# A change to a kernel

A Trainium2 kernel in raw Bass. Each change is traced through the code before it is run; then its result is given, and at the end why.

## The inputs

The reference program's inputs, by name, type and shape:

~~~text
x: float32 [4, 512, 256]
ctx_1024: float32 [4, 512, 256]
mask_1x1xSxS2_bf1: bool [1, 1, 512, 512]
mask_BxSxS2_ik1: int32 [4, 512, 512]
mask_BxS2_bf0: bool [4, 512]
L0_attn_w_q: float32 [16, 16, 16]
L0_attn_w_k: float32 [16, 16, 16]
L0_attn_w_v: float32 [16, 16, 16]
L0_xattn_Wv: float32 [16, 16]
L0_xattn_Wk: float32 [16, 16]
L0_xattn_Wq: float32 [16, 16]
L0_xattn_Wo: float32 [256, 256]
L0_xattn_bo: float32 [256]
L0_ffn_sim_matrix: float32 [256, 16]
L0_ffn_gates: float32 [16]
L0_ffn_q_proj: float32 [16, 256, 64]
L0_ffn_k_proj: float32 [16, 256, 64]
L0_ffn_v_proj: float32 [16, 256, 64]
L0_ffn_o_proj: float32 [16, 64, 256]
L1_attn_Wq: float32 [256, 256]
L1_attn_Wkv: float32 [512, 256]
L1_attn_Wo: float32 [256, 256]
L1_xattn_Wq: float32 [256, 256]
L1_xattn_bq: float32 [256]
L1_xattn_Wk: float32 [256, 256]
L1_xattn_bk: float32 [256]
L1_xattn_Wv: float32 [256, 256]
L1_xattn_bv: float32 [256]
L1_xattn_Wo: float32 [256, 256]
L1_xattn_bo: float32 [256]
L1_ffn_W_fc: float32 [1024, 256]
L1_ffn_ln_w: float32 [1024]
L1_ffn_ln_b: float32 [1024]
L1_ffn_W_proj: float32 [256, 1024]
L2_attn_Wqkv: float32 [256, 768]
L2_attn_bqkv: float32 [768]
L2_attn_gamma_q: float32 [256]
L2_attn_beta_q: float32 [256]
L2_attn_gamma_k: float32 [256]
L2_attn_beta_k: float32 [256]
L2_attn_Wo: float32 [256, 256]
L2_attn_bo: float32 [256]
L2_xattn_Wq: float32 [1024, 256]
L2_xattn_bq: float32 [1024]
L2_xattn_Wk: float32 [1024, 256]
L2_xattn_bk: float32 [1024]
L2_xattn_Wv: float32 [1024, 256]
L2_xattn_bv: float32 [1024]
L2_xattn_Wo: float32 [256, 1024]
L2_xattn_bo: float32 [256]
L2_ffn_rms_w: float32 [256]
L2_ffn_gate_w: float32 [8, 256]
L2_ffn_W1: float32 [8, 256, 1024]
L2_ffn_b1: float32 [8, 1024]
L2_ffn_W2: float32 [8, 1024, 256]
L2_ffn_b2: float32 [8, 256]
L3_attn_Wqkv: float32 [256, 768]
L3_attn_Wout: float32 [256, 256]
L3_attn_bout: float32 [256]
L3_xattn_W: float32 [256, 256]
L3_xattn_b: float32 [256]
L3_xattn_D: float32 [1, 256]
L3_ffn_hasher_w: float32 [32, 256]
L3_ffn_keys: float32 [64, 32]
L3_ffn_values_down: float32 [64, 256, 32]
L3_ffn_values_up: float32 [64, 32, 256]
L3_ffn_scale: float32 [1]
~~~

## The kernel

This version passes the check below. Parts that the changes do not touch are left out, as marked.

~~~python
from contextlib import ExitStack, contextmanager
import concourse.bass as bass
import numpy as np
from concourse import mybir
F32 = mybir.dt.float32
BF16 = mybir.dt.bfloat16
F32R = mybir.dt.float32r
I32 = mybir.dt.int32
U32 = mybir.dt.uint32
U8 = mybir.dt.uint8
ALU = mybir.AluOpType
ACT = mybir.ActivationFunctionType
AX = mybir.AxisListType
B, T, D, P = 4, 512, 256, 128
# ... lines 15 to 17 left out
PAIRS = H // 2
# ... lines 19 to 21 left out
DK = 64
F = 1024
EXPERTS, HIDDEN_CHUNKS = 8, F // P
MIX, MIXD = 16, 64
SLOTS, SLOTD = 64, 32
# ... lines 27 to 33 left out
WIDTHS = {
# ... lines 35 to 49 left out
    "L3_ffn": [("hash", 64), ("keys", 64), ("down", 4096), ("up", 4096), ("spread", 2048), ("scale", 1)],
# ... lines 51 to 55 left out
TILES = B * T // P + EXPERTS - 1
HALF_TILES = (TILES + 1) // 2
# ... lines 58 to 64 left out
    return sum(width for _, width in WIDTHS[name])
# ... lines 66 to 75 left out
        for _ in range(products):
# ... lines 77 to 90 left out
class Product:
    def __init__(self, engine, rows, cols, mms, out, finish, split=None):
        self.engine, self.rows, self.cols, self.mms = engine, rows, cols, mms
# ... lines 94 to 100 left out
def finished(eng, p, ps):
    src = ps[0:p.rows, 0:p.cols]
# ... lines 103 to 125 left out
def products(net, table, name="products"):
    owner = [p.engine for p in table]
    with net.block() as (block, sem):
        product_done, act_done, dve_done = sem("product"), sem("finished"), sem("finished")
        @block.tensor
        def _(pe):
            for n, p in enumerate(table):
# ... lines 133 to 136 left out
                for where, lhsT, rhs, start, stop, turn in p.mms:
                    dst = bank[0:p.rows, where] if where is not None else bank[0:p.rows, 0:p.cols]
# ... lines 139 to 159 left out
def cols_out(engine, w, width, src, m, out, finish=COPY, rows=P, n=T, bias=None):
    chunks = src.shape[1]
    terms = [(w[:, k * width + m:k * width + m + rows], src[:, k, :]) for k in range(chunks)]
    return Product(engine, rows, n, summed(terms), out, finish)
# ... lines 164 to 557 left out
def stack_parts(net, jobs, qs, ks, v, values, vbias, rope=None):
    v_engine = ["dve" if vbias is not None else alternate(t) for t in range(NT)]
    square = jobs[0][2] is not None
    outputs = 2 * PAIRS
    by_act = [m % 2 or m // 2 % 2 == 0 for m in range(outputs)]
    by_dve = [m % 2 or m // 2 % 2 == 1 for m in range(outputs)]
    halves = [slice(j * STACK, (j + 1) * STACK) for j in range(2)]
    with ExitStack() as ctx:
# ... lines 566 to 569 left out
        with net.block() as (block, sem):
# ... lines 571 to 577 left out
            def _(pe):
# ... lines 579 to 595 left out
                for m in range(outputs):
# ... lines 597 to 627 left out
            def _(act):
# ... lines 629 to 639 left out
                for m in range(outputs):
# ... lines 641 to 648 left out
            def _(dve):
# ... lines 650 to 665 left out
                for m in range(outputs):
# ... lines 667 to 713 left out
def add_output(net, x, src, chunks, rows, w):
    table = []
    for t in range(NT):
        terms = [(src[0:rows, c, t * P:(t + 1) * P], w[0:rows, c * D:(c + 1) * D]) for c in range(chunks)]
# ... lines 718 to 1112 left out
def L2_xattn(net, W, x, xn, xc, cc, raw_mask, mask_loaded, room, **_):
    with ExitStack() as ctx:
# ... lines 1115 to 1121 left out
        low, up = slice(0, DK), slice(DK, P)
        products_of_heads = ROUND
        for r in range(H // ROUND):
            first = r * ROUND
            with net.block() as (block, sem):
# ... lines 1127 to 1129 left out
                def _(pool):
                    for j, extra in enumerate((up, low)):
                        pool.memset(qb[extra, j:ROUND:2, :].bitcast(F32), 0.0).then_inc(zeroed, 1)
                    pool.wait_ge(zeroed, 2)
                    if r == 0:
                        for j, extra in enumerate((up, low)):
                            pool.memset(kb[extra, j:ROUND:2, :].bitcast(F32), 0.0).then_inc(extra_zeroed, 1)
                        pool.wait_ge(extra_zeroed, 2)
                        for j, extra in enumerate((up, low)):
# ... lines 1139 to 1161 left out
                def _(act):
                    for n in range(products_of_heads):
# ... lines 1164 to 1166 left out
                        for j, (own, other) in enumerate(((low, up), (up, low))):
# ... lines 1168 to 1173 left out
                def _(dve):
                    for n in range(products_of_heads):
# ... lines 1176 to 1178 left out
                        for j, (own, other) in enumerate(((low, up), (up, low))):
# ... lines 1180 to 1195 left out
            many_heads(net, lambda h: [(ka[:, h, :], qa[:, h, :]), (kb[:, h, :], qb[:, h, :])],
                       lambda i: (qb[:, i, :], low if i % 2 else up), lambda kt, u: v[:, kt, u, :], DK,
# ... lines 1198 to 1202 left out
def L2_ffn(net, W, x, xn, xc, xr_d, route_d, b, **_):
    with ExitStack() as ctx:
# ... lines 1205 to 1209 left out
        with net.block() as (block, sem):
            step, mean_done, root_done, rows_done = sem("step"), sem("mean square"), sem("1/root"), sem("rows")
# ... lines 1212 to 1263 left out
                sp.wait_ge(net.routed, 32)
def place_tokens(net, pos, weight, tiles_of, one_hot, rms, gates_d, xr_d, xs_d):
    cols = B * NT
    with ExitStack() as ctx:
        sb = lambda name, shape, dt=F32: net.sbuf(name, shape, dt, ctx=ctx)
        rows, routes = sb("rows", [P, cols, D]), sb("routes", [P, B, 2, NT])
        hot, spot = sb("hot", [P, cols, EXPERTS]), sb("spot", [P, cols, EXPERTS])
        counts, tiles, ends, starts = (sb(name, [P, EXPERTS]) for name in ("counts", "tiles", "ends", "starts"))
        steps, over = sb("steps", [P, cols]), sb("over", [P, EXPERTS, cols])
        posf, past, tilef = sb("posf", [P, cols]), sb("past", [P, TILES, EXPERTS]), sb("tilef", [P, TILES])
        with net.block() as (block, sem):
            step, hot_done, ranks_done, loaded = sem("step"), sem("one-hot"), sem("ranks and counts"), sem("routes")
            rows_loaded, pos_done = sem("rows"), sem("positions")
            @block.sync
            def _(sp):
                sp.dma_start(routes[:, :, :, :], gates_d.rearrange("b p i t -> p b i t")).then_inc(loaded, 16)
                sp.dma_start(rows[:, :, :], xr_d.rearrange("b (t p) d -> p (b t) d", p=P)).then_inc(rows_loaded, 16)
            @block.tensor
            def _(pe):
                pe.wait_ge(hot_done, 1)
                flat = hot[:, :, :].rearrange("p t e -> p (t e)")
                pe.matmul(net.psum[:, 0, 0:P], net.ones_pp, flat, start=True, stop=True)
                for t in range(cols - 1):
                    pe.matmul(net.psum[:, 1, (t + 1) * EXPERTS:P].rearrange("p (t e) -> p t e", e=EXPERTS), net.ones_pp,
                              hot[:, t, :].unsqueeze(1).broadcast_to([P, cols - 1 - t, EXPERTS]), start=t == 0,
                              stop=False, skip_group_check=True)
                mm = pe.matmul(net.psum[:, 1, 0:P], net.earlier, flat, start=False, stop=True, skip_group_check=True)
                mm.then_inc(ranks_done, 1)
                net.keep_warm(pe, 2 * WARM_ROUTER)
            @block.vector
            def _(dve):
                n = 0
                def then(ins):
                    nonlocal n
                    n += 1
                    ins.then_inc(step, 1)
                    dve.wait_ge(step, n)
                dve.wait_ge(loaded, 16)
                dve.tensor_copy(weight[:, :].rearrange("p (b t) -> p b t", b=B), routes[:, :, 1, :])
                dve.tensor_tensor(hot[:, :, :].rearrange("p (b t) e -> p b t e", b=B),
                                  net.iota[:, 0:EXPERTS].unsqueeze(1).unsqueeze(1).broadcast_to([P, B, NT, EXPERTS]),
                                  routes[:, :, 0, :].unsqueeze(3).broadcast_to([P, B, NT, EXPERTS]), ALU.is_equal).then_inc(hot_done, 1)
                then(dve.tensor_scalar(steps[:, :], net.iota[:, 0:cols], float(P), None, ALU.mult))
                dve.wait_ge(ranks_done, 1)
                then(dve.tensor_reduce(counts[:, :], net.psum[:, 0, 0:P].rearrange("p (t e) -> p e t", e=EXPERTS), AX.X, ALU.add))
                then(dve.tensor_tensor(over[:, :, :], counts[:, :].unsqueeze(2).broadcast_to([P, EXPERTS, cols]),
                                       steps[:, :].unsqueeze(1).broadcast_to([P, EXPERTS, cols]), ALU.is_gt))
                then(dve.tensor_reduce(tiles[:, :], over[:, :, :], AX.X, ALU.add))
                then(dve.tensor_copy(ends[:, :], tiles[:, :]))
                for e in range(1, EXPERTS):
                    then(dve.tensor_tensor(ends[:, e:e + 1], ends[:, e:e + 1], ends[:, e - 1:e], ALU.add))
                then(dve.tensor_tensor(starts[:, :], ends[:, :], tiles[:, :], ALU.subtract))
                then(dve.tensor_scalar(starts[:, :], starts[:, :], float(P), None, ALU.mult))
                then(dve.tensor_tensor(spot[:, :, :], net.psum[:, 1, 0:P].rearrange("p (t e) -> p t e", e=EXPERTS),
                                       starts[:, :].unsqueeze(1).broadcast_to([P, cols, EXPERTS]), ALU.add))
                then(dve.tensor_tensor(spot[:, :, :], spot[:, :, :], hot[:, :, :], ALU.mult))
                then(dve.tensor_reduce(posf[:, :], spot[:, :, :], AX.X, ALU.add))
                dve.tensor_copy(pos[:, :], posf[:, :]).then_inc(pos_done, 1)
                then(dve.tensor_tensor(past[:, :, :], ends[:, :].unsqueeze(1).broadcast_to([P, TILES, EXPERTS]),
                                       net.iota[:, 0:TILES].unsqueeze(2).broadcast_to([P, TILES, EXPERTS]), ALU.is_le))
                then(dve.tensor_reduce(tilef[:, :], past[:, :, :], AX.X, ALU.add))
                then(dve.tensor_scalar(tilef[:, :], tilef[:, :], EXPERTS - 1.0, None, ALU.min))
                dve.tensor_copy(tiles_of[:, :], tilef[:, :])
                dve.tensor_scalar(one_hot[:, :, :], tilef[:, :].unsqueeze(2).broadcast_to([P, TILES, P]), net.expert_rows, None,
                                  ALU.is_equal)
            @block.gpsimd
            def _(pool):
                pool.wait_ge(pos_done, 1)
                pool.wait_ge(rows_loaded, 16)
                for c in range(cols):
                    pool.indirect_dma_start(out=xs_d[:, :], out_offset=bass.IndirectOffsetOnAxis(ap=pos[:, c:c + 1], axis=0),
                                            in_=rows[:, c, :], in_offset=None).then_inc(net.scattered, 16)
                pool.wait_ge(net.scattered, 16 * cols)
def expert_tiles(net, rms, tiles_of, one_hot, up_w, down_w, w1, w2, bias_d, xs_d, ys_d):
    with ExitStack() as ctx:
        sb = lambda name, shape, dt=F32: net.sbuf(name, shape, dt, ctx=ctx)
        rows = sb("sorted_rows", [P, TILES, D])
        bias, bias_parts = sb("bias", [P, F + D]), sb("bias_parts", [P, F + D], F32R)
        xt = sb("tokens_c", [P, 2, NC, P])
        h, ht = sb("h", [P, 2, F]), sb("hidden_c", [P, 2, HIDDEN_CHUNKS, P])
# ... lines 1344 to 1350 stand in the diff
            flipped, ht_done_a, ht_done_d = sem("a half of hidden transposed"), sem("copied by ScalarE"), sem("copied by VectorE")
            y_done, y_read = sem("down"), sem("output copied")
# ... lines 1353 to 1363 stand in the diff
                def share(n):
                    first, last = shares[n]
# ... lines 1366 to 1384 stand in the diff
                    for n, (first, last) in enumerate(shares):
                        if i == first:
                            pe.wait_ge(rows_loaded[n], 16)
                    if i >= 1:
                        pe.wait_ge(xt_done, NC * i)
                    for c in range(NC):
                        mm = pe.transpose(net.psum[:, 7, c * P:(c + 1) * P], rows[:, i, c * P:(c + 1) * P], net.ident)
                    mm.then_inc(turned_done, 1)
                def up(i, half):
                    if half == 0:
                        pe.wait_ge(xt_done, NC * (i + 1))
                        pe.wait_ge(net.up_loaded[i % 2], 16 * (i // 2 + 1))
                    if i >= 2:
                        pe.wait_ge(silu_done, 2 * (i - 2) + half + 1)
                    bank = net.psum[:, 2 * (i % 2) + half, :]
                    at = half * BANK
                    pe.matmul(bank, one_hot[:, i, :], bias_parts[:, at:at + BANK], start=True, stop=False)
                    for c in range(NC):
                        mm = pe.matmul(bank, xt[:, i % 2, c, :], up_w[i % 2][:, c * F + at:c * F + at + BANK], start=False, stop=c == NC - 1)
                    mm.then_inc(up_done, 1)
                def flip(i):
                    for half in range(2):
                        pe.wait_ge(silu_done, 2 * i + half + 1)
                        if i:
                            pe.wait_ge(ht_done_d if half else ht_done_a, i)
                        for f in range(4):
                            at = (4 * half + f) * P
                            mm = pe.transpose(net.psum[:, 4 + half, f * P:(f + 1) * P], h[:, i % 2, at:at + P], net.ident)
                        mm.then_inc(flipped, 1)
                def down(i):
                    pe.wait_ge(net.down_loaded[i % 2], 16 * (i // 2 + 1))
                    if i:
                        pe.wait_ge(y_read, i)
                    bank = net.psum[:, 6, 0:D]
                    pe.matmul(bank, one_hot[:, i, :], bias_parts[:, F:F + D], start=True, stop=False)
                    for f in range(HIDDEN_CHUNKS):
                        if f % 4 == 0:
                            pe.wait_ge(ht_done_d if f else ht_done_a, i + 1)
                        mm = pe.matmul(bank, ht[:, i % 2, f, :], down_w[i % 2][:, f * D:(f + 1) * D], start=False,
                                       stop=f == HIDDEN_CHUNKS - 1)
                    mm.then_inc(y_done, 1)
                turn(0)
                pe.wait_ge(low_done, 1)
                up(0, 0)
                turn(1)
                up(0, 1)
                for i in range(TILES):
                    if i + 1 < TILES:
                        up(i + 1, 0)
                    flip(i)
                    if i + 2 < TILES:
                        turn(i + 2)
                    if i + 1 < TILES:
                        up(i + 1, 1)
                    down(i)
            @block.scalar
            def _(act):
                act.wait_ge(bias_loaded, 16)
                act.activation(bias_parts[:, :], bias[:, :], ACT.Copy).then_inc(high_done, 1)
                def silu(i, half):
                    act.wait_ge(up_done, 2 * i + half + 1)
                    if i >= 2:
# ... lines 1447 to 1452 stand in the diff
                    if i + 1 < TILES:
                        silu(i + 1, 0)
                    act.wait_ge(flipped, 2 * i + 1)
                    if i >= 2:
                        act.wait_ge(y_done, i - 1)
                    act.activation(ht[:, i % 2, 0:4, :], net.psum[:, 4, :].rearrange("p (f n) -> p f n", f=4), ACT.Copy)\
# ... lines 1459 to 1464 stand in the diff
                dve.tensor_tensor(bias_parts[32:64, :], bias[32:64, :], bias_parts[32:64, :].bitcast(F32), ALU.subtract).then_inc(low_done, 1)
                def scale(i):
                    dve.wait_ge(turned_done, i + 1)
                    if i >= 2:
                        dve.wait_ge(up_done, 2 * (i - 1))
                    for c in range(NC):
                        dve.tensor_scalar(xt[:, i % 2, c, :], net.psum[:, 7, c * P:(c + 1) * P], rms[:, c:c + 1], None, ALU.mult)\
                           .then_inc(xt_done, 1)
                scale(0)
                scale(1)
                for i in range(TILES):
                    dve.wait_ge(flipped, 2 * i + 2)
                    if i >= 2:
                        dve.wait_ge(y_done, i - 1)
                    dve.tensor_copy(ht[:, i % 2, 4:8, :], net.psum[:, 5, :].rearrange("p (f n) -> p f n", f=4)).then_inc(ht_done_d, 1)
                    if i + 2 < TILES:
# ... lines 1481 to 1487 stand in the diff
    with ExitStack() as ctx:
        mine, all_x = net.sbuf("expert_rows", [P, cols, D], ctx=ctx), net.sbuf("all_x", [P, cols, D], ctx=ctx)
        with net.block() as (block, sem):
            x_loaded, added, stored = sem("x"), sem("added to x"), sem("x stored")
            @block.gpsimd
            def _(pool):
                for c in range(cols):
                    pool.indirect_dma_start(out=mine[:, c, :], out_offset=None, in_=ys_d[:, :],
                                            in_offset=bass.IndirectOffsetOnAxis(ap=pos[:, c:c + 1], axis=0)).then_inc(net.fetched[c // NT], 16)
            @block.vector
            def _(dve):
                dve.wait_ge(x_loaded, 16)
                for c in range(cols):
                    if c % NT == 0:
                        dve.wait_ge(net.fetched[c // NT], 16 * NT)
                    dve.scalar_tensor_tensor(out=all_x[:, c, :], in0=mine[:, c, :], scalar=weight[:, c:c + 1], in1=all_x[:, c, :],
                                             op0=ALU.mult, op1=ALU.add).then_inc(added, 1)
            @block.sync
            def _(sp):
                sp.dma_start(all_x[:, :, :], x_mid.rearrange("b (t p) d -> p (b t) d", p=P)).then_inc(x_loaded, 16)
                for n in range(B):
                    sp.wait_ge(added, NT * (n + 1))
                    sp.dma_start(x_late[n].rearrange("(t p) d -> p t d", p=P), all_x[:, n * NT:(n + 1) * NT, :]).then_inc(stored, 16)
                    if n == B - 1:
                        sp.dma_start(x_late[B].rearrange("(t p) d -> p t d", p=P), all_x[:, n * NT:(n + 1) * NT, :]).then_inc(stored, 16)
                sp.wait_ge(stored, 16 * (B + 1))
                for signal, to, source in then_fetch:
                    sp.dma_start(to, source).then_inc(signal, 16)
def L3_attn(net, W, x, xn, xc, **_):
    def jobs(j, c):
        w, wr = (W["wk"], W["wkr"]) if j else (W["wq"], W["wqr"])
        return chunk_terms(w, xc, c), chunk_terms(wr, xc, c), None
    narrow_attention(net, W, x, xc, xc, HD ** -0.5, True, None, jobs=jobs, rope=(W["cos"], W["sin"]))
def L3_xattn(net, W, x, xn, xc, ct, cc, kmask, b, **_):
    with ExitStack() as ctx:
        sb = lambda name, shape, dt=F32: net.sbuf(name, shape, dt, ctx=ctx)
        q, k = sb("q", [P, NC, T]), sb("k", [P, NC, T])
        raw, keep, gone = sb("raw", [P, T // 4], I32), sb("keep", [P, T]), sb("gone", [P, T])
        table = []
        for c in range(NC):
            table.append(cols_out("act", W["w"], D, xc, c * P, q[:, c, :], ("act", ACT.Relu, W["b"][:, c:c + 1], 1.0)))
            table.append(cols_out("dve", W["w"], D, cc, c * P, k[:, c, :], ("scalar", W["b"][:, c:c + 1], 0.0, ALU.add, ALU.max)))
        products(net, table)
        with net.block() as (block, sem):
            loaded = sem("mask")
            @block.sync
            def _(sp):
                sp.dma_start(raw[:, :], kmask[b].partition_broadcast(P)).then_inc(loaded, 16)
            @block.vector
            def _(dve):
                for c in range(NC):
                    dve.tensor_scalar(k[:, c, :], k[:, c, :], W["d"][:, c:c + 1], None, ALU.mult)
                dve.wait_ge(loaded, 16)
                dve.tensor_scalar(keep[:, :], raw[:, :].bitcast(U8), 0, None, ALU.is_equal)
                dve.tensor_scalar(gone[:, :], raw[:, :].bitcast(U8), 0, MASKED, ALU.not_equal, ALU.mult)
        def finish(dve, t, ps, inverse):
            return dve.scalar_tensor_tensor(out=x[:, t, :], in0=ps, scalar=inverse, in1=x[:, t, :],
                                            op0=ALU.mult, op1=ALU.add)
        wide_attention(net, [q[:, c, :] for c in range(NC)], [k[:, c, :] for c in range(NC)],
                       lambda c: ct[:, c, :], D, False, finish, keep=keep[:, :], gone=gone[:, :])
def L3_ffn(net, W, x, xn, xc, **_):
    with ExitStack() as ctx:
        sb = lambda name, shape, dt=F32: net.sbuf(name, shape, dt, ctx=ctx)
        hc, sim = sb("hc", [SLOTD, 1, T]), sb("sim", [P, NT, SLOTS])
        top, index, indexf = sb("top", [P, NT, 8]), sb("index", [P, NT, 8], U32), sb("indexf", [P, NT, 8])
        e, tot, gate, hit = sb("e", [P, NT, 4]), sb("tot", [P, NT]), sb("gate", [P, NT, SLOTS]), sb("hit", [P, NT, SLOTS])
        parts, gate_c, spread = sb("parts", [P, NT, 2, SLOTS]), sb("gate_c", [P, T], F32R), sb("spread", [P, SLOTS * SLOTD], F32R)
        products(net, [Product("act", SLOTD, T, summed([(W["hash"][:, c * SLOTD:(c + 1) * SLOTD], xc[:, c, :]) for c in range(NC)]),
                               hc[:, 0, :], COPY)])
        products(net, [Product("act", P, SLOTS, summed([(hc[:, 0, t * P:(t + 1) * P], W["keys"][0:SLOTD, :])]), sim[:, t, :], COPY)
                       for t in range(NT)])
        with net.block() as (block, sem):
            step, shifted, exped, ready, turned_done = (sem("step"), sem("values - max"), sem("exp"), sem("gates"),
                                                        sem("gates transposed"))
            spread_done = sem("the matrix that spreads the gates")
            @block.vector
            def _(dve):
                n = 0
                def then(ins):
                    nonlocal n
# ... lines 1568 to 1611 left out
        with net.block() as (block, sem):
            down_done, spread_done, silu_done, weighed = sem("down product"), sem("gates spread"), sem("silu"), sem("weighed")
            @block.tensor
            def _(pe):
                for n in range(chunks):
                    if n >= 2:
                        pe.wait_ge(weighed, n - 1)
                    for c in range(NC):
                        at = c * SLOTS * SLOTD + n * P
                        mm = pe.matmul(net.psum[:, n % 2, :], W["down"][:, at:at + P], xc[:, c, :], start=c == 0, stop=c == 1)
# ... lines 1622 to 1638 left out
        for t in range(NT):
            terms = [(proj[:, c, t * P:(t + 1) * P], W["up"][:, c * D:(c + 1) * D]) for c in range(chunks)]
# ... lines 1641 to 1644 left out
def decoder(nc, x_d, ctx_d, mask_d, mask_t_d, kmask_d, w1_d, w2_d, bias_d, earlier_d, consts_d, select_d, packs_d, ternary_d, kept_d, out_d,
            batches=B):
    with ExitStack() as ctx:
# ... lines 1648 to 1676 left out
        x_loaded, ctx_loaded = (ctx.enter_context(nc.semaphore(name)) for name in ("x_loaded", "context_loaded"))
# ... lines 1678 to 1683 left out
        with net.block() as (block, sem):
            loaded_consts, w_loaded = sem("constants"), sem("L1_ffn's weights")
            raw_select = arenas[1][:, -16 * P:].rearrange("p (i m) -> p i m", m=P)
            cleared, blank_stored = sem("zeros"), sem("zeros stored")
            zeros = room[:, HALF_TILES * D:2 * HALF_TILES * D].rearrange("p (i d) -> p i d", d=D)
            sorted_tiles = kept_d["sorted"].rearrange("(i p) d -> p i d", p=P)
# ... lines 1690 to 1693 left out
            def _(sp):
# ... lines 1695 to 1701 left out
                for at in (0, HALF_TILES):
                    n = min(HALF_TILES, TILES - at)
# ... lines 1704 to 1715 left out
        def change_batch(to=None, source=None):
            output = source is xn
            with net.block() as (block, sem):
                out_ready, turned_done = sem("output copied"), sem("context transposed")
                stored = sem("output stored")
                @block.sync
                def _(sp):
                    if output:
                        sp.wait_ge(out_ready, 1)
                    if to is not None:
                        sp.dma_start(to, source[:, :, :] if output else source).then_inc(stored, 16)
                        sp.wait_ge(stored, 16)
# ... lines 1728 to 1752 left out
        def run_layers(sublayers, x_from, x_to):
            blocks_start = net.turn
            with nc.Fori(0, batches) as b:
                clear_loads()
                for s, name in enumerate(sublayers):
# ... lines 1758 to 1769 left out
                    with ExitStack() as around:
# ... lines 1771 to 1775 left out
                        BODIES[name](net, W, x=x, xn=xn, xc=xc, ct=ct, cc=cc, raw_mask=raw_mask, mask_loaded=mask_loaded, room=room,
                                     kmask=kmask_d, xr_d=kept_d["rows"], route_d=kept_d["routes"], b=b, parts=parts)
# ... lines 1778 to 1784 left out
        with ExitStack() as phase:
            pos, weight = net.sbuf("pos", [P, B * NT], U32, ctx=phase), net.sbuf("weight", [P, B * NT], ctx=phase)
            tiles_of, one_hot = net.sbuf("tiles_of", [P, TILES], I32, ctx=phase), net.sbuf("one_hot", [P, TILES, P], F32R, ctx=phase)
# ... lines 1788 to 1799 left out
            place_tokens(net, pos, weight, tiles_of, one_hot, rms, kept_d["routes"], kept_d["rows"], kept_d["sorted"])
            expert_tiles(net, rms, tiles_of, one_hot, up_w, down_w, w1_d, w2_d, bias_d, kept_d["sorted"], kept_d["answers"])
# ... lines 1802 to 1807 left out
def on_rows(a, rows=P):
# ... lines 1809 to 1829 left out
def pack(i):
# ... lines 1831 to 1845 left out
    packs = {
# ... lines 1847 to 1873 left out
        "L3_ffn": dict(hash=by_chunk(i["L3_ffn_hasher_w"].T), keys=on_rows(i["L3_ffn_keys"].T),
                       down=by_chunk(i["L3_ffn_values_down"].transpose(1, 0, 2).reshape(D, SLOTS * SLOTD)),
                       up=by_chunk(i["L3_ffn_values_up"].reshape(SLOTS * SLOTD, D)), spread=spread,
# ... lines 1877 to 1884 left out
def constants():
# ... lines 1886 to 1897 left out
    expert_rows[0:EXPERTS, 0] = expert_rows[32:32 + EXPERTS, 0] = np.arange(EXPERTS)
# ... lines 1899 to 1907 left out
    for which, places in enumerate(((0, 2), (1,), (0, 1), (2,))):
# ... lines 1909 to 1914 left out
def expert_biases(b1, b2):
    out = np.zeros((P, F + D), np.float32)
    out[0:EXPERTS] = out[32:32 + EXPERTS] = np.concatenate([b1, b2], 1)
# ... lines 1918 to 1931 left out
def kernel(**inputs):
# ... lines 1933 to 1942 left out
    kept = {name: nc.dram_tensor(name, shape, F32, kind="Internal").ap() for name, shape in
            (("x_mid", (B, T, D)), ("x_late", (B + 1, T, D)), ("rows", (B, T, D)), ("routes", (B, P, 2, NT)),
             ("sorted", (TILES * P, D)), ("answers", (TILES * P, D)))}
# ... lines 1946 to 1949 left out
~~~

## The check

Each version is built for the chip and then run in the instruction-level simulator with its race detector on. The run must end, and the outputs must be finite and agree with the reference within bounds. A version can fail by a data race, a semaphore race, a deadlock, NaN or inf, wrong values, a read of memory that it has not written, or a refusal by the build. The simulator fills memory that was never written with NaN and refuses most reads of bytes that still belong to an earlier tile.

## Change 1, to the kernel above

~~~diff
--- before.py
+++ after.py
@@ -1344,7 +1344,7 @@
         y = sb("y", [P, 2, D])
         shares = [(i, min(i + 6, TILES)) for i in range(0, TILES, 6)]
         with net.block() as (block, sem):
-            rows_loaded, bias_loaded, stored = [sem("sorted rows") for _ in shares], sem("biases"), sem("outputs stored")
+            rows_loaded, bias_loaded, stored = [sem("sorted rows") for _ in shares], sem("biases"), [sem("outputs stored") for _ in range(2)]
             high_done, low_done = sem("high part of the biases"), sem("low part of the biases")
             turned_done, xt_done = sem("tokens transposed"), sem("tokens scaled")
             up_done, silu_done = sem("a half of up"), sem("silu of a half")
@@ -1353,11 +1353,13 @@
             @block.sync
             def _(sp):
                 sp.dma_start(bias[:, :], bias_d).then_inc(bias_loaded, 16)
-                def weights(i):
+                def up(i):
                     e = sp.value_load(tiles_of[0:1, i:i + 1], min_val=0, max_val=EXPERTS - 1)
                     if i >= 2:
                         sp.wait_ge(up_done, 2 * (i - 1))
                     sp.dma_start(up_w[i % 2], w1[e]).then_inc(net.up_loaded[i % 2], 16)
+                def down(i):
+                    e = sp.value_load(tiles_of[0:1, i:i + 1], min_val=0, max_val=EXPERTS - 1)
                     if i >= 2:
                         sp.wait_ge(y_done, i - 1)
                     sp.dma_start(down_w[i % 2], w2[e]).then_inc(net.down_loaded[i % 2], 16)
@@ -1366,19 +1368,19 @@
                     sp.dma_start(rows[:, first:last, :], xs_d[first * P:last * P, :].rearrange("(i p) d -> p i d", p=P))\
                       .then_inc(rows_loaded[n], 16)
                 share(0)
-                weights(0)
-                weights(1)
+                up(0)
+                down(0)
+                up(1)
                 for n in range(1, len(shares)):
                     share(n)
-                for i in range(TILES):
-                    if i >= 2:
-                        weights(i)
-                    if i >= 1:
-                        sp.wait_ge(y_read, i)
-                        sp.dma_start(ys_d[(i - 1) * P:i * P, :], y[:, (i - 1) % 2, :]).then_inc(stored, 16)
-                sp.wait_ge(y_read, TILES)
-                sp.dma_start(ys_d[(TILES - 1) * P:TILES * P, :], y[:, (TILES - 1) % 2, :]).then_inc(stored, 16)
-                sp.wait_ge(stored, 16 * TILES)
+                down(1)
+                up(2)
+                for i in range(2, TILES):
+                    if i + 1 < TILES:
+                        up(i + 1)
+                    down(i)
+                for n in range(2):
+                    sp.wait_ge(stored[n], 16 * ((TILES + 1 - n) // 2))
             @block.tensor
             def _(pe):
                 def turn(i):
@@ -1447,6 +1449,9 @@
                         act.wait_ge(flipped, 2 * (i - 2) + half + 1)
                     act.activation(h[:, i % 2, half * BANK:(half + 1) * BANK], net.psum[:, 2 * (i % 2) + half, :], ACT.Silu)\
                        .then_inc(silu_done, 1)
+                def store(i):
+                    act.wait_ge(y_read, i + 1)
+                    act.dma_start(ys_d[i * P:(i + 1) * P, :], y[:, i % 2, :]).then_inc(stored[i % 2], 16)
                 silu(0, 0)
                 silu(0, 1)
                 for i in range(TILES):
@@ -1459,6 +1464,9 @@
                        .then_inc(ht_done_a, 1)
                     if i + 1 < TILES:
                         silu(i + 1, 1)
+                    if i:
+                        store(i - 1)
+                store(TILES - 1)
             @block.vector
             def _(dve):
                 dve.wait_ge(high_done, 1)
@@ -1481,7 +1489,7 @@
                         scale(i + 2)
                     dve.wait_ge(y_done, i + 1)
                     if i >= 2:
-                        dve.wait_ge(stored, 16 * (i - 1))
+                        dve.wait_ge(stored[i % 2], 16 * (i // 2))
                     dve.tensor_copy(y[:, i % 2, :], net.psum[:, 6, 0:D]).then_inc(y_read, 1)
 def return_tokens(net, pos, weight, ys_d, x_mid, x_late, then_fetch):
     cols = B * NT
~~~

### Trace

**Step 1. The hunks in order.**
- `stored` becomes a list of two semaphores.
- SP: `weights(i)` is split into `up(i)` and `down(i)`, each with its own `value_load`. They touch `up_w`, `down_w`, `net.up_loaded` and `net.down_loaded`.
- SP: the order becomes up 0, down 0, up 1, shares 1 to 3, down 1, up 2, then up(i+1) and down(i). The output stores leave SP, and the final wait covers both semaphores.
- ACT: `store(i)` is added. It waits on `y_read`, reads `y[:, i % 2, :]`, writes rows of `ys_d` and increments `stored[i % 2]`. It is called late in each trip after trip 0 and once after the loop.
- DVE: the wait before writing `y` becomes `stored[i % 2] >= 16 * (i // 2)`.

**Step 2. Sizes.** TILES = 4·512/128 + 7 = 23. The shares are (0,6), (6,12), (12,18), (18,23). The block takes one semaphore more, and no buffer grows. Repeated semaphore names already occur in `rows_loaded`. The local names `up` and `down` in SP's function are separate from those in PE's function.

**Step 3. Which weights are loaded, and how often?** Up runs for 0, 1, 2, then i+1 for i = 2..21, giving 3..22: 23 loads. Down runs for 0, 1, then 2..22: also 23. Even slots receive 12 loads and odd slots 11. PE waits for `16 * (i // 2 + 1)`: tile 0 needs 16, tile 2 needs 32 and tile 22 needs 192, on parity 0. Tile 21 needs 176 on parity 1. The counts match.

**Step 4. Can an early `up(i + 1)` overwrite weights in use?** Up 2 waits for `up_done >= 2`, which both halves of PE's tile 0 supply. Up 3 waits for 4, so both halves of tile 1 have finished reading `up_w[1]`. Up 22 waits for 42, so tile 20 is finished. The increment sits on the last matmul of each half, and PE completes matmuls in program order. PE has also passed its `up_loaded` wait for the old tile by then, so two loads never fill one semaphore together. Each reuse is closed by `sp.wait_ge(up_done, 2 * (i - 1))`.

**Step 5. And `down_w`?** Down 2 waits for `y_done >= 1`, down 3 for 2, down 22 for 21. Each shows that PE's down product for tile i−2 is complete. Down 0 and 1 are the first writes to their slots, as before. Moving down 1 behind the shares changes no bytes, and PE's down product 1 still waits for `down_loaded[1] >= 16`.

**Step 6. Does SP's new order block itself?** Up 2 waits for both up halves of tile 0. These need share 0 (which holds tiles 0 and 1), up weight 0, the biases and ScalarE/VectorE work; all the loads are issued earlier. Up 3 waits for `up_done` 4. PE reaches `up(1, 1)` in trip 0, before down product 0, with up weight 1 issued. Down 2 then waits for down product 0, whose weight was the third transfer issued. In a middle trip, i = 10, up 11 needs `up_done` 20, produced by `up(9, 1)` in PE's trip 8. Earlier PE work needs down weights only up to 7 and up weights up to 9, all issued. Down 10 needs `y_done` 9, the product of tile 8, whose weight is issued. In the last trip only down 22 remains, needing `y_done` 21 and thus down weight 20. SP makes progress throughout.

**Step 7. ACT's added wait.** Could ScalarE sit in `store` while PE needs it? In trip 0 nothing is stored. In trip 1 ACT runs silu(2,0), copies half of `ht` for tile 1, runs silu(2,1), then waits for `y_read >= 1`. The copy of y 0 needs down product 0, which uses `ht` for tile 0; ACT's half of it is already written in trip 0. DVE also does `scale(2)` first; it waits for `turned_done` 3, and PE's `turn(2)` precedes down product 0. In trip 10 store 9 needs `y_read` 10. Down product 9 needs ACT's trip-9 copy and earlier silus, all behind ACT in its queue. The last call, store 22, needs `y_read` 23, after ACT has supplied everything for tile 22. No cycle forms here.

**Step 8. DVE's side of the stores.** y 2 waits for `stored[0] >= 16`, from store 0 in ACT trip 1. y 3 waits for `stored[1] >= 16`, from store 1 in trip 2. y 10 waits for `stored[0] >= 80`, exactly stores 0, 2, 4, 6, 8. y 22 waits for 176, eleven earlier even stores. ACT issues store i−2 in trip i−1, and that needs only y i−2, so the wait can be met. y i cannot be written until store i−2 has landed, and store i waits for that write; one transfer at most is in flight per semaphore. The full multiple of 16 is what shows landed data, as the Trainium skill's DMA page states.

**Step 9. Is the store's source valid?** `act.wait_ge(y_read, i + 1)` names a semaphore incremented by the `tensor_copy` itself, so the bytes are present. The transfer is fp32 to fp32, SBUF to DRAM; ScalarE's queue may issue it under the DMA page. The destinations are disjoint 128-row pieces, ending at row 2944 = 23·128.

**Step 10. Which waits went away with SP's store block?** The removed `y_read` waits guarded y only, and ACT now holds them. Weight reuse has its own waits. The final wait asks for 16·12 = 192 and 16·11 = 176, exactly 12 even and 11 odd stores. The later gather from `ys_d` is in another block, after SP's wait; the block's closing code is left out, but SP's old stores relied on this same completion wait with Pool as the reader.

**Step 11. The second `value_load`.** SP now makes 46 loads instead of 23. Each reads `tiles_of[0:1, i:i+1]`, int32, written in the preceding block and unchanged here, so both loads give the same expert. Whether 46 loaded values fit the registers depends on builder code not printed, and the Trainium skill does not say. This stays a residual risk, not a finding.

**Step 12. Weighing.** No race, wrong count or cycle was found. The riskiest new access is ACT's read of `y[:, i % 2, :]` against DVE's rewrite two tiles later. It is closed by `dve.wait_ge(stored[i % 2], 16 * (i // 2))` with the preceding `y_read` wait. The forecast is a pass, with the register count of the extra loads as the remaining doubt.

Verdict before the run: it passes the check (chance of passing: 88 in 100).

### Result

The version passed the check.

## Why change 1 passed

A near version failed with a semaphore race:

~~~text
SemaphoreRace: DVE (I-9569) waits for semaphore $105 sem_0_5 >= 16, which can be met by Activation (I-9306) (incremented it to 16) and also by Activation (I-9317) (incremented it to 32): on hardware the wait may pass after either.
~~~

From that version to this one:

~~~diff
--- before.py
+++ after.py
@@ -1345,5 +1345,5 @@
         shares = [(i, min(i + 6, TILES)) for i in range(0, TILES, 6)]
         with net.block() as (block, sem):
-            rows_loaded, bias_loaded, stored = [sem("sorted rows") for _ in shares], sem("biases"), sem("outputs stored")
+            rows_loaded, bias_loaded, stored = [sem("sorted rows") for _ in shares], sem("biases"), [sem("outputs stored") for _ in range(2)]
             high_done, low_done = sem("high part of the biases"), sem("low part of the biases")
             turned_done, xt_done = sem("tokens transposed"), sem("tokens scaled")
@@ -1380,5 +1380,6 @@
                         up(i + 1)
                     down(i)
-                sp.wait_ge(stored, 16 * TILES)
+                for n in range(2):
+                    sp.wait_ge(stored[n], 16 * ((TILES + 1 - n) // 2))
             @block.tensor
             def _(pe):
@@ -1451,5 +1452,5 @@
                 def store(i):
                     act.wait_ge(y_read, i + 1)
-                    act.dma_start(ys_d[i * P:(i + 1) * P, :], y[:, i % 2, :]).then_inc(stored, 16)
+                    act.dma_start(ys_d[i * P:(i + 1) * P, :], y[:, i % 2, :]).then_inc(stored[i % 2], 16)
                 silu(0, 0)
                 silu(0, 1)
@@ -1489,5 +1490,5 @@
                     dve.wait_ge(y_done, i + 1)
                     if i >= 2:
-                        dve.wait_ge(stored, 16 * (i - 1))
+                        dve.wait_ge(stored[i % 2], 16 * (i // 2))
                     dve.tensor_copy(y[:, i % 2, :], net.psum[:, 6, 0:D]).then_inc(y_read, 1)
 def return_tokens(net, pos, weight, ys_d, x_mid, x_late, then_fetch):
~~~

The riskiest place is the reuse of the two `y` slots. ACT's `store(1)` waits only for `y_read` >= 2, so it can be in flight together with `store(0)`.

In the near version both incremented one `stored`, and DVE waited for 16 before rewriting slot 0 for tile 2. The message says that this wait can be met by the increment to 16 or by the one to 32. The repair touches only `stored`, and the increments to 16 and 32 are its first two, so the two Activation instructions are stores 0 and 1. The skill's DMA page gives the chip's rule: two transfers in flight on one semaphore can fill the count with partial completions, so each in-flight slot needs its own. DVE could then overwrite slot 0 while store 0 still reads it (not run on a chip).

Here `.then_inc(stored[i % 2], 16)` and `dve.wait_ge(stored[i % 2], 16 * (i // 2))` separate the slots. Before `y` 2, only store 0 can reach 16 on `stored[0]`. Store 2 waits for that copy's `y_read`, so each semaphore has one store in flight.

The original kernel also had one `stored` and the same DVE wait, with the stores on SP among weight loads. Why it passed is not worked out here.

The trace in hindsight. Step 8 decided it: store i waits for the copy that itself waits for store i−2, so "one transfer at most is in flight per semaphore". Its counts hold on recount: 80 for `y` 10, 176 for `y` 22, and step 10's final 192 and 176.

Step 6 is false in "the third transfer issued": SP issues the biases, share 0 and up 0 first, so down 0 is the fourth. The progress argument is unaffected.

Step 11 rested on builder code not printed; the pass settles that the 46 value loads build. Step 10 left the block's closing code open, and the checker accepted the later gather.

To carry over. When double-buffered stores move to another engine's queue, check whether the stores of both slots can be in flight at once. If they can, a wait that frees one slot must not share its semaphore with a store that it does not count, unless that store's increment is ordered after the wait or after the increments that the wait counts; a semaphore for each slot, with one store in flight on each, meets this.
